# A change to a kernel

A Trainium2 kernel in raw Bass. Each change is traced through the code before it is run; then its result is given, and at the end why.

## The inputs

From the reference program:

~~~python
kernel_name = 'mk_flamingo_gated_d4_seqx_r4_6a131f'
~~~

The reference program's inputs, by name, type and shape:

~~~text
x: float32 [16, 256, 256]
ctx_1024: float32 [16, 256, 256]
mask_BxS2_bk1: bool [16, 256]
g_xattn: float32 [4]
g_ffn: float32 [4]
L0_xattn_Wq: float32 [256, 256]
L0_xattn_Wk: float32 [256, 256]
L0_xattn_Wv: float32 [256, 256]
L0_xattn_Wo: float32 [256, 256]
L0_xattn_lambda_q1: float32 [8]
L0_xattn_lambda_k1: float32 [8]
L0_xattn_lambda_q2: float32 [8]
L0_xattn_lambda_k2: float32 [8]
L0_xattn_subln_w: float32 [16]
L0_ffn_cn_w1: float32 [256, 256]
L0_ffn_cn_b1: float32 [256]
L0_ffn_cn_w2: float32 [256, 128]
L0_ffn_cn_b2: float32 [128]
L0_ffn_cn_w3: float32 [128, 64]
L0_ffn_cn_b3: float32 [64]
L0_ffn_cn_w4: float32 [64, 1]
L0_ffn_cn_b4: float32 [1]
L0_ffn_gc_w1: float32 [256, 128]
L0_ffn_gc_b1: float32 [128]
L0_ffn_gc_w2: float32 [128, 64]
L0_ffn_gc_b2: float32 [64]
L0_ffn_gc_w3: float32 [64, 1]
L0_ffn_gc_b3: float32 [1]
L0_ffn_adaptive_range: float32 [1]
L1_xattn_Wq: float32 [256, 512]
L1_xattn_Wkv: float32 [256, 1024]
L1_xattn_Wo: float32 [512, 256]
L1_xattn_ln_x_g: float32 [256]
L1_xattn_ln_x_b: float32 [256]
L1_xattn_ln_l_g: float32 [256]
L1_xattn_ln_l_b: float32 [256]
L1_xattn_ln_o_g: float32 [256]
L1_xattn_ln_o_b: float32 [256]
L1_ffn_router_w: float32 [256, 8]
L1_ffn_router_b: float32 [8]
L1_ffn_routed_w1: float32 [8, 256, 128]
L1_ffn_routed_w3: float32 [8, 256, 128]
L1_ffn_routed_w2: float32 [8, 128, 256]
L1_ffn_shared_w1: float32 [2, 256, 128]
L1_ffn_shared_w3: float32 [2, 256, 128]
L1_ffn_shared_w2: float32 [2, 128, 256]
L2_xattn_Wq: float32 [256, 256]
L2_xattn_bq: float32 [256]
L2_xattn_Wk: float32 [256, 256]
L2_xattn_bk: float32 [256]
L2_xattn_Wv: float32 [256, 256]
L2_xattn_bv: float32 [256]
L2_xattn_Wo: float32 [256, 256]
L2_xattn_bo: float32 [256]
L2_ffn_q_w: float32 [256, 256]
L2_ffn_q_b: float32 [256]
L2_ffn_k_w: float32 [256, 128]
L2_ffn_k_b: float32 [128]
L2_ffn_v_w: float32 [256, 128]
L2_ffn_v_b: float32 [128]
L2_ffn_o_w: float32 [256, 256]
L2_ffn_o_b: float32 [256]
L2_ffn_router_w: float32 [256, 8]
L2_ffn_router_b: float32 [8]
L2_ffn_w1: float32 [8, 256, 512]
L2_ffn_b1: float32 [8, 512]
L2_ffn_w2: float32 [8, 512, 256]
L2_ffn_b2: float32 [8, 256]
L3_xattn_Wq: float32 [256, 256]
L3_xattn_bq: float32 [256]
L3_xattn_Wk: float32 [256, 256]
L3_xattn_bk: float32 [256]
L3_xattn_Wv: float32 [256, 256]
L3_xattn_bv: float32 [256]
L3_ffn_w1: float32 [1024, 256]
L3_ffn_b1: float32 [1024]
L3_ffn_w2: float32 [256, 1024]
L3_ffn_b2: float32 [256]
~~~

## The kernel

This version passes the check below. Parts that the changes do not touch are left out, as marked.

~~~python
from contextlib import ExitStack
import numpy as np
import concourse.bass as bass
from concourse import mybir
P = 128
BATCH, T, D = 16, 256, 256
SLOTS = 2
PASSES = BATCH // SLOTS
TT = T // P
FC = D // P
EPS = 1e-5
LAMBDA_INIT = 0.8 - 0.6 * float(np.exp(-0.3 * 12))
L1_HEADS, L1_DIM = 8, 64
L1_KEYS = 2 * T
KT = L1_KEYS // P
MOE1, MOE1_ROUTED, MOE1_COLS = 10, 8, 2 * 128 + 2 * 128 + 256
MOE2, MOE2_COLS = 8, 2 * 512 + 4 * 256
STREAM_COLS = 2 * MOE2_COLS
RING1, RING2 = STREAM_COLS // MOE1_COLS, 2
EXPS = 2
RSQRT_MAGIC = float(0x5F3759DF)
MASKED = 3.0e38
ALU = mybir.AluOpType
ACT = mybir.ActivationFunctionType
AX_X = mybir.AxisListType.X
# ... lines 26 to 33 left out
RESIDENT = [
# ... lines 35 to 48 left out
RESIDENT_COLS = sum(n for _, n in RESIDENT)
STAGE = [("sel8q", 256), ("sel8k", 256), ("sel16q", 256), ("sel16k", 256), ("sel1", 1024), ("f3_w2", 2048)]
STAGE_COLS = sum(n for _, n in STAGE)
class HeadPlan:
    def __init__(self, name, heads, dim, v_of, group):
        self.name, self.heads, self.dim, self.v_of = name, heads, dim, v_of
        self.rows = group
        self.per_chunk = P // group if group else 0
        self.per_unit = 2 if group else 1
        self.units = heads // self.per_unit
        self.chunks = heads // self.per_chunk if group else 0
        self.shifts = self.chunks // 4 if group else 1
        self.units_per_item = 4 // self.per_unit if group else 1
        self.items = self.units // self.units_per_item
        self.backs = self.items // 4
    def place(self, h):
        return h // self.per_chunk, self.rows * (h % self.per_chunk)
    def item_starts(self, u):
        return u % self.units_per_item == 0
    def item_ends(self, u):
        return u % self.units_per_item == self.units_per_item - 1
# ... lines 70 to 72 left out
F2 = HeadPlan("f2", 16, 8, lambda h: h, 32)
PLANS = {a.name: a for a in (L0, L1, L2, F2)}
AUG8, AUG16 = 24, 56
SIGNALS = {
# ... lines 77 to 81 left out
    "s_mx": ("l0.max", "l1.max", "l2.max", "f2.max", "l3.max"), "s_qaug": ("l0.shift", "l2.shift", "f2.shift"),
    "s_mT": ("l1.shift", "l3.shift"), "s_P": ("l0.exp", "l1.exp", "l2.exp", "f2.exp"), "s_P3": ("l3.exp",),
    "s_pv": ("l0.pv", "l1.pv", "l2.pv", "f2.pv"), "s_back": ("l0.back", "l1.back", "l2.back", "f2.back"),
    "s_o": ("l0.norm",), "s_aT": ("l0.oT", "l1.oT", "l2.oT", "f2.oT"),
    "s_xadd": ("l0.out", "l1.out", "f1.down", "l2.out", "f2.down", "f2.b2", "l3.pv", "f3.out"),
    "s_gm": ("f0.mean",), "s_gw": ("f0.g3",), "s_g": ("f0.g1", "f0.g2", "f0.g3"), "s_hid": ("f0.h1", "f0.h2", "f0.h3"),
    "s_tht": ("f0.t",), "s_cur": ("f0.turn",), "s_cT": ("f0.cT",),
    "s_kvT": ("l1.cT", "l1.xT"), "s_qz": ("l1.q",), "s_k1": ("l1.kc", "l1.kl"), "s_v1": ("l1.vc", "l1.vl"),
    "s_lg": ("f1.lg", "f2.lg"), "s_top": ("f1.lg", "f2.lg"), "s_act": ("f1.gate", "f2.gate"), "s_silu": ("f1.up",),
    "s_up1": ("f1.up",), "s_gelu2": ("f2.up",), "s_up2": ("f2.up",), "s_w2hi": ("f2.w",), "s_w2": ("f2.w",), "s_xs": ("f2.xs",), "s_gt": ("f2.gate",), "s_cTr": ("f2.cTr",), "s_mla": ("f2.mla",),
    "s_qk3": ("l3.k", "l3.q"), "s_v3": ("l3.v",), "s_hq": ("f3.h",), "s_xfin": ("f3.out",),
}
READ = {
    "ctxT": "s_ctxT", **{n: "s_xnT" for n in SIGNALS["s_xnT"]}, **{n: "s_lo" for n in SIGNALS["s_lo"]},
    "l0.v": "s_v", "l2.v": "s_v", "f2.v": "s_v", **{n: "s_ksp" for n in SIGNALS["s_ksp"]}, **{n: "s_qsp" for n in SIGNALS["s_qsp"]},
    **{n: "s_mx" for n in SIGNALS["s_mx"]}, **{n: "s_qaug" for n in SIGNALS["s_qaug"]}, "l1.shift": "s_mT", "l3.shift": "s_mT",
    **{n: "s_P" for n in SIGNALS["s_P"]}, "l3.exp": "s_P3", **{n: "s_back" for n in SIGNALS["s_back"]},
    **{n: "s_aT" for n in SIGNALS["s_aT"]}, **{n: "s_xadd" for n in SIGNALS["s_xadd"]}, "f0.g1": "s_g", "f0.g2": "s_g", "f0.g3": "s_g",
    "f0.h1": "s_hid", "f0.h2": "s_hid", "f0.h3": "s_hid", "f0.t": "s_tht", "f0.cT": "s_cT", "l1.cT": "s_kvT", "l1.xT": "s_kvT",
# ... lines 101 to 104 left out
def steps_of(s, *names):
    return [(n.split(":")[0], s, int(n.split(":")[1]) if ":" in n else 0) for n in names]
def scores(plan, s):
    n = plan.name
    return [(n + ".max", s, u) for u in range(plan.units)] + [(n + ".shift", s, c) for c in range(plan.shifts)]
def values(plan, s):
    n, steps, backs = plan.name, [], 0
    for u in range(plan.units + 1):
        if u < plan.units:
            steps.append((n + ".exp", s, u))
        if u:
            steps.append((n + ".pv", s, u - 1))
        if u > 1 and (u - 1) // plan.units_per_item // 4 > backs:
            steps.append((n + ".back", s, backs))
            backs += 1
    return steps + [(n + ".back", s, k) for k in range(backs, plan.backs)]
def experts(n, s, count):
    return [(f"{n}.{what}", s, e) for e in range(count) for what in ("up", "down")]
def slot_steps(s):
    cycles = [(f"f0.{n}", s, c) for c in (1, 2) for n in ("cT", "h1", "h2", "h3", "t", "turn")]
    return (
        steps_of(s, "l0.ln", "l0.xT", "l0.q", "l0.qs:0", "l0.qs:1") + scores(L0, s) + values(L0, s)
        + steps_of(s, "l1.init", "l0.norm", "l0.oT", "l0.out", "f0.ln", "f0.xT", "f0.mean", "f0.h1:0", "f0.g1", "f0.h2:0", "f0.g2",
                   "f0.h3:0", "f0.g3", "f0.t:0", "f0.turn:0") + cycles
        + steps_of(s, "f0.add", "l1.ln", "l1.xT", "l1.q", "l1.kl", "l1.vl") + scores(L1, s) + values(L1, s)
        + steps_of(s, "l2.init", "l1.oT", "l1.out", "f1.ln", "f1.xT", "f1.lg", "f1.gate") + experts("f1", s, MOE1)
        + steps_of(s, "l2.ln", "l2.xT", "l2.bias", "l2.q", "l2.qs:0", "l2.qs:1") + scores(L2, s) + values(L2, s)
        + steps_of(s, "f2.init", "l2.oT", "l2.out", "f2.ln", "f2.xT", "f2.hs", "f2.k", "f2.v", "f2.ks:0", "f2.ks:1",
                   "f2.q", "f2.qs:0", "f2.qs:1") + scores(F2, s) + values(F2, s)
        + steps_of(s, "l3.init", "f2.oT", "f2.mla", "f2.xs", "f2.lg", "f2.gate", "f2.cTr", "f2.b2") + experts("f2", s, MOE2)
        + steps_of(s, "l3.ln", "l3.xT", "l3.q", "l3.max", "l3.shift", "l3.exp", "l3.pv", "f3.ln", "f3.xT", "f3.h:0", "f3.h:1",
                   "f3.out"))
def context_steps(s):
    lists = [
        steps_of(s, "l0.init", "ctxT", "l0.k", "l0.v", "l0.ks:0", "l0.ks:1"),
        steps_of(s, "l1.cln", "l1.cT", "l1.kc", "l1.vc"),
        steps_of(s, "l2.k", "l2.v", "l2.ks:0", "l2.ks:1"),
        steps_of(s, "l3.k", "l3.v"),
    ]
    if s == 0:
        lists.append([("f2.w", s, e) for e in range(MOE2)])
    return lists
ORDER = (
    "1017110167107000007007000006000700060660660006000600060600000660060660600600606060006000600666066066"
    "6666066066666066666606666066600026602600000200060660066020068008668666668600000606060600606600606060"
    "6060600000666066606600606006660600606066066066660660660606666606060600660609603660663606066006606063"
    "0066006063066906000609009060600006066066060060606060600006000060060660660666660606006006606066006006"
    "600600006666606066006060606006606006000600606605660666666066060666064666060605A666066506065060650606"
    "506005606056A0660660406660606006600066060060"
)
def in_order():
    lists = [iter(steps) for s in range(SLOTS) for steps in (slot_steps(s), *context_steps(s))]
    return [next(lists[int(n, 16)]) for n in ORDER]
SCHEDULE = in_order()
def numbered(steps):
    return {step: n + 1 for n, step in enumerate(steps)}
def steps_named(*names):
    return [step for step in SCHEDULE if step[0] in names]
COUNT = {sem: numbered(steps_named(*names)) for sem, names in SIGNALS.items()}
COUNT["s_mp"] = numbered([x for x in SCHEDULE if x[0].endswith(".shift") and x[2] == 0])
COUNT["s_oT"] = numbered([x for x in SCHEDULE if x[0].endswith(".pv") and x[0] != "l3.pv" and PLANS[x[0][:2]].item_ends(x[2])])
ITEM = numbered([x for x in SCHEDULE if x[0].endswith(".pv") and x[0] != "l3.pv" and PLANS[x[0][:2]].item_starts(x[2])])
UNIT_STEPS = steps_named(*READ)
UNIT = numbered(UNIT_STEPS)
BEFORE = {"l1": L0, "l2": L1, "f2": L2, "l3": F2}
def build(nc, x_in, ctx_in, mask_in, resident_in, stage_in, moe1_in, moe2_in, out):
    with ExitStack() as ctx:
        def sb(name, shape, dt=F32):
            return ctx.enter_context(nc.sbuf_tensor(name, shape, dt))
        def sem(name):
            return ctx.enter_context(nc.semaphore(name))
# ... lines 176 to 180 left out
        def mat(name, k):
            return W_[name].rearrange("p (k n) -> p k n", k=k)
# ... lines 183 to 192 left out
        def over(name, shape):
            return nc.alloc_sbuf_tensor_at(name, shape, F32R, offset=nc.sbuf_base - int(np.prod(shape[1:])) * 4)
        stream = sb("stream", [P, STREAM_COLS])
        stream_lo = over("stream_lo", [P, STREAM_COLS])
# ... lines 197 to 207 left out
        def per_slot(name, shape, dt=F32):
            return [sb(f"{name}{s}", shape, dt) for s in range(SLOTS)]
        def shared(name, shape, dt, name2, shape2):
            first, second = [], []
            for s in range(SLOTS):
                first.append(sb(f"{name}{s}", shape, dt))
                n = int(np.prod(shape[1:])) * 4
                second.append(nc.alloc_sbuf_tensor_at(f"{name2}{s}", shape2, F32, offset=nc.sbuf_base - n))
            return first, second
# ... lines 217 to 224 left out
        qsp, qz = shared("qsp", [P, 8, T], F32R, "qz", [P, L1_HEADS, T])
        ksp, k1 = shared("ksp", [P, 8, T], F32R, "k1", [P, 4, L1_KEYS])
        va = per_slot("va", [P, KT * L1_HEADS * (L1_DIM + 1)])
# ... lines 228 to 234 left out
        mT = per_slot("mT", [P, T], BF16)
        gate = per_slot("gate", [P, TT, 8])
        rms = per_slot("rms", [P, 32])
        gsm = per_slot("gsm", [P, 64])
        b2q, b2h = W_["f3_b2"], tmp[:, 0:D // 2].bitcast(F16)
        l1g, l1b, l2bo = W_["lno_g"], W_["lno_b"], W_["l2_bo"]
        wbank = [ctx.enter_context(nc.psum_tensor(f"w{i}", [P, 1024], F32)) for i in range(3)]
        obank = [ctx.enter_context(nc.psum_tensor(f"o{i}", [P, 512], F32)) for i in range(2)]
        s_res = sem("s_res")
        s_stage = sem("s_stage")
        s_setup = sem("s_setup")
        s_setup_act = sem("s_setup_act")
        s_pass_end = sem("s_pass_end")
        s_go = sem("s_go")
        s_out = sem("s_out")
        S = {n: sem(n) for n in (*COUNT, "s_wfull", "s_dve", "s_pool", "s_x0", "s_x1", "s_cx0", "s_cx1",
                                 *(f"s_moe1_{n}" for n in range(RING1)), *(f"s_moe2_{n}" for n in range(RING2)))}
        s_x, s_cx = [S["s_x0"], S["s_x1"]], [S["s_cx0"], S["s_cx1"]]
        def after(name, step, s, u=0):
            return S[name], COUNT[name][step, s, u]
        def full(eng, step, s, u=0):
            eng.wait_ge(S["s_wfull"], UNIT[step, s, u])
            return wbank[(UNIT[step, s, u] - 1) % 3]
        def by_heads(plan, s):
            return va[s][:, 0:1024].rearrange("p (k h d) -> p k h d", k=TT, h=16)
        def by_heads1(s):
            return va[s][:, :].rearrange("p (k h d) -> p k h d", k=KT, h=L1_HEADS)
        def tokens(buf, chunks=FC):
            return buf[:, 0:TT * chunks * P].rearrange("p (t c) -> p t c", t=TT)
        def spread_views(plan, buf, w, j):
            c = plan.shifts
            to = buf[:, 0:4 * c, :].rearrange("p (c j b) t -> p c j b t", c=c, j=2)[:, :, j]
            frm = w[:, :].rearrange("p (b c t) -> p c b t", b=2, c=2)[:, 0:c]
            return to, frm
        def expert1(e):
            w = stream[:, e % RING1 * MOE1_COLS:(e % RING1 + 1) * MOE1_COLS]
            return (w[:, 0:256].rearrange("p (k n) -> p k n", k=FC), w[:, 256:512].rearrange("p (k n) -> p k n", k=FC),
                    w[:, 512:768].rearrange("p (k n) -> p k n", k=1))
        def expert2(e):
            cols = slice(e % RING2 * MOE2_COLS, (e % RING2 + 1) * MOE2_COLS)
            return ksp[e % RING2][:, :, :].rearrange("p a t -> p (a t)"), stream_lo[:, cols], stream[:, cols]
        def first_and_second(w):
            return w[:, 0:1024].rearrange("p (k n) -> p k n", k=FC), w[:, 1024:2048].rearrange("p (k n) -> p k n", k=4)
        block = ctx.enter_context(nc.Block())
        def pass_end(eng, i):
            eng.drain().then_inc(s_pass_end, 1)
            eng.wait_ge(s_go, i + 1)
        @block.tensor
        def _(pe):
            ident = W_["ident"]
            def take(step, s, u=0):
                n = UNIT[step, s, u] - 1
                if n >= 3:
                    last = UNIT_STEPS[n - 3]
                    pe.wait_ge(*after(READ[last[0]], *last))
                return wbank[n % 3]
            def filled(mm):
                mm.then_inc(S["s_wfull"], 1)
            def transpose_tokens(w, n_chunks, cols_of):
                for c in range(n_chunks):
                    for tt in range(TT):
                        mm = pe.transpose(w[:, c * T + tt * P:c * T + tt * P + P], cols_of(tt, c), ident)
                return mm
            def transpose_features(w, src, n_chunks=FC):
                return transpose_tokens(w, n_chunks, lambda tt, c: src[:, tt, c * P:(c + 1) * P])
            def by_features(w, weight, act, m0, ms, col0=0):
                for j in range(ms):
                    for k in range(FC):
                        mm = pe.matmul(w[:, col0 + j * T:col0 + j * T + T],
                                       weight[:, k, (m0 + j) * P:(m0 + j + 1) * P], act[:, k, :],
                                       start=(k == 0), stop=(k == FC - 1))
                return mm
            def by_tokens(w, act, weight, n, kc, tiles=TT, stride=None):
                for tt in range(tiles):
                    o = tt * (stride or n)
                    for k in range(kc):
                        mm = pe.matmul(w[:, o:o + n], act[:, k, tt * P:(tt + 1) * P], weight[:, k, :],
                                       start=(k == 0), stop=(k == kc - 1))
                return mm
# ... lines 314 to 412 left out
            def values_by_exps(plan, s, u):
# ... lines 414 to 418 left out
                if u == 0:
                    if plan is L1:
                        pe.wait_ge(*after("s_v1", "l1.vc", s))
                    pe.wait_ge(*(after("s_v1", "l1.vl", s) if plan is L1 else after("s_v", st + ".v", s)))
                pe.wait_ge(*after("s_P", st + ".exp", s, u))
                o = obank[i % 2]
                if plan is L1:
# ... lines 426 to 437 left out
            def back(plan, s, k):
                w = take(plan.name + ".back", s, k)
                pe.wait_ge(*after("s_oT", plan.name + ".pv", s, (4 * k + 4) * plan.units_per_item - 1))
                m = L1_DIM + 1 if plan is L1 else P
                for i in range(4):
                    for tt in range(TT):
                        mm = pe.transpose(w[:, i * T + tt * P:i * T + tt * P + m],
                                          oth[s][0:m, i, tt * P:(tt + 1) * P], ident[0:m, 0:m])
                filled(mm)
# ... lines 447 to 491 left out
            def ffn_1(what, s, e):
                w1, w3, w2 = expert1(e)
                w = take("f1." + what, s, e)
                if what == "lg":
                    pe.wait_ge(*after("s_xnT", "f1.xT", s))
                    filled(by_tokens(w, xnT[s], mat("r1_w", FC), 8, FC))
                elif what == "up":
# ... lines 499 to 501 left out
                else:
                    pe.wait_ge(*after("s_up1", "f1.up", s, e))
                    filled(by_tokens(w, oth[s][:, 1:2, :], w2, D, 1))
            def ffn_2(what, s, e):
# ... lines 506 to 511 left out
                elif what == "lg":
                    pe.wait_ge(*after("s_mla", "f2.mla", s))
                    mm = by_tokens(w, xnT[s], mat("r2_w", FC), 8, FC)
                elif what == "cTr":
                    pe.wait_ge(*after("s_gt", "f2.gate", s))
                    for tt in range(TT):
                        mm = pe.transpose(w[0:8, tt * P:(tt + 1) * P], gate[s][:, tt, :], ident)
                elif what == "b2":
                    pe.wait_ge(*after("s_cTr", "f2.cTr", s))
                    for tt in range(TT):
                        mm = pe.matmul(w[:, tt * D:(tt + 1) * D], kvT[s][0:8, 1, tt * P:(tt + 1) * P], W_["f2_b2"][0:8, :],
                                       start=True, stop=True)
                elif what == "up":
                    pe.wait_ge(*after("s_w2", "f2.w", 0, e))
                    pe.wait_ge(*after("s_xs", "f2.xs", s))
                    hi, lo = (first_and_second(p)[0] for p in expert2(e)[0:2])
                    xhi, xlo = qsp[s][:, 4:6, :], qsp[s][:, 6:8, :]
                    for j in range(4):
                        parts = [(wt, a, k) for wt, a in ((hi, xhi), (lo, xhi), (hi, xlo)) for k in range(FC)]
                        for n, (wt, a, k) in enumerate(parts):
                            mm = pe.matmul(w[:, j * T:(j + 1) * T], wt[:, k, j * P:(j + 1) * P], a[:, k, :],
                                           start=(n == 0), stop=(n == len(parts) - 1))
                else:
                    pe.wait_ge(*after("s_up2", "f2.up", s, e))
                    hi, lo = (first_and_second(p)[1] for p in expert2(e)[0:2])
                    for tt in range(TT):
                        parts = [(a, wt, k) for a, wt in ((ob_hi[s], hi), (oth_lo[s], hi), (ob_hi[s], lo)) for k in range(4)]
                        for n, (a, wt, k) in enumerate(parts):
                            mm = pe.matmul(w[:, tt * D:(tt + 1) * D], a[:, k, tt * P:(tt + 1) * P], wt[:, k, :],
                                           start=(n == 0), stop=(n == len(parts) - 1))
                filled(mm)
            def layer_3(what, s):
# ... lines 544 to 565 left out
                else:
                    pe.wait_ge(*after("s_P3", "l3.exp", s))
                    pe.wait_ge(*after("s_v3", "l3.v", s))
                    v3 = va[s][:, 0:TT * (D + 1)].rearrange("p (k n) -> p k n", k=TT)
                    mm = by_tokens(w, oth[s][:, 0:2, :], v3, D + 1, TT, stride=512)
                filled(mm)
            def ffn_3(what, s, c):
                w = take("f3." + what, s, c)
                if what == "h":
                    pe.wait_ge(*after("s_xnT", "f3.xT", s))
                    filled(by_features(w, mat("f3_w1", FC), xnT[s], 4 * c, 4))
                else:
                    pe.wait_ge(*after("s_hq", "f3.h", s, 1))
                    hq = ob[s][:, 0:512].bitcast(FP8).rearrange("p (m t) -> p m t", m=8)
                    filled(by_tokens(w, hq, w2q, D, 8))
# ... lines 581 to 617 left out
        def _(act):
            act.wait_ge(s_res, 16)
            for j, (name, a) in enumerate((("g_x", 0), ("g_f", 4))):
                act.activation(tg[:, a:a + 4], W_[name], ACT.Tanh).then_inc(s_setup_act, 1)
            act.wait_ge(s_setup, 2)
            act.activation(nlam[:, 2:4], nlam[:, 0:2], ACT.Exp).then_inc(s_setup_act, 1)
            act.wait_ge(s_setup, 3)
            def evac(out_ap, in_ap, sig):
                act.activation(out_ap, in_ap, ACT.Copy).then_inc(S[sig], 1)
            def chunks_of(w, n=FC):
                return w[:, 0:n * T].rearrange("p (c t) -> p c t", c=n)
            def biased(dst, w, bias, n, func=ACT.Identity, **more):
                for c in range(n):
                    h = act.activation(dst[:, c, :], w[:, c * T:(c + 1) * T], func, bias=bias[:, c:c + 1], **more)
                return h
# ... lines 633 to 658 left out
            def exps(plan, s, u):
                w = full(act, plan.name + ".exp", s, u)
                n = COUNT["s_P"][plan.name + ".exp", s, u] - 1
                if n >= EXPS:
                    act.wait_ge(S["s_pv"], n - EXPS + 1)
                scale = {"l0": 8 ** -0.5, "l1": 1.0 / L1_DIM, "l2": 0.25, "f2": 8 ** -0.5}[plan.name]
                act.activation(pt[:, n % EXPS, :], w[:, :], ACT.Exp, scale=scale).then_inc(S["s_P"], 1)
            def keep_item(plan, s, u):
                i = u // plan.units_per_item
                if i >= 4:
                    full(act, plan.name + ".back", s, i // 4 - 1)
                act.wait_ge(*after("s_pv", plan.name + ".pv", s, u))
                m = L1_DIM + 1 if plan is L1 else P
                bank = obank[(COUNT["s_oT"][plan.name + ".pv", s, u] - 1) % 2]
                evac(oth[s][0:m, i % 4, :], bank[0:m, 0:T], "s_oT")
            with act.Fori(0, PASSES) as it:
                for step, s, u in SCHEDULE:
# ... lines 676 to 697 left out
                    elif step == "f0.g3":
                        act.wait_ge(*after("s_g", "f0.g2", s))
                        act.activation(qz[s][0:64, 4, 0:P], onesf[0:64, :], ACT.Copy, scale=gsm[s][0:64, 3:4]).then_inc(S["s_gw"], 1)
                        w = full(act, step, s)
                        act.activation(gsm[s][:, 4:5], w[:, 0:1], ACT.Tanh, scale=0.5, bias=halfb[:, 1:2]).then_inc(S["s_g"], 1)
# ... lines 703 to 737 left out
                    elif step == "f1.gate":
                        act.wait_ge(*after("s_top", "f1.lg", s))
                        act.activation(gsm[s][:, 4:6], gsm[s][:, 2:4], ACT.Tanh, scale=0.5).then_inc(S["s_act"], 1)
                    elif step == "f1.up":
                        w = full(act, step, s, u)
                        act.activation(oth[s][:, 0, :], w[:, 0:T], ACT.Silu).then_inc(S["s_silu"], 1)
                    elif step == "f2.mla":
                        biased(xnT[s], full(act, step, s), W_["f2_ob"], FC).then_inc(S["s_mla"], 1)
                    elif step == "f2.gate":
                        act.wait_ge(*after("s_top", "f2.lg", s))
# ... lines 748 to 751 left out
                    elif step == "f2.up":
                        biased(oth[s], full(act, step, s, u), W_["f2_b1"][:, 4 * u:4 * u + 4], 4, ACT.Gelu).then_inc(S["s_gelu2"], 1)
                    elif step in ("l3.q", "l3.k"):
                        o = 0 if what == "q" else 2
# ... lines 756 to 765 left out
        def _(dve):
            chain = [0]
            def link(ins):
                chain[0] += 1
                ins.then_inc(S["s_dve"], 1)
                dve.wait_ge(S["s_dve"], chain[0])
            def signal(ins, name, step, s, u=0):
                ins.then_inc(S[name], 1)
                dve.wait_ge(*after(name, step, s, u))
            def stats_of(src, to):
                for tt in range(TT):
                    h = dve.bn_stats(stats[:, tt, :], src(tt))
                link(h)
                for tt in range(TT):
                    h = dve.bn_aggr(to[:, tt, :], stats[:, tt, :])
                return h
            def rsqrt(v, y):
                t = nt[:, 0:v.shape[-1]]
                link(dve.tensor_scalar(y.bitcast(I32), v.bitcast(I32), -0.5, RSQRT_MAGIC, ALU.mult, ALU.add))
                for _ in range(3):
                    link(dve.scalar_tensor_tensor(t, y, -0.5, y, ALU.mult, ALU.mult))
                    link(dve.tensor_tensor(t, t, v, ALU.mult))
                    link(dve.scalar_tensor_tensor(y, t, 1.5, y, ALU.add, ALU.mult))
# ... lines 789 to 804 left out
            def add_to_x(step, s, u, gate_ap, stride=D):
                w = full(dve, step, s, u)
                for tt in range(TT):
                    h = dve.scalar_tensor_tensor(x[s][:, tt, :], w[:, tt * stride:tt * stride + D], gate_ap(tt), x[s][:, tt, :],
                                                 ALU.mult, ALU.add)
                signal(h, "s_xadd", step, s, u)
            def spread_attention(plan, what, s, u):
# ... lines 812 to 837 left out
                elif what == "shift":
                    if u == 0:
                        dve.wait_ge(*after("s_mx", st + ".max", s, plan.units - 1))
                        m, hb = mx[s][:, :, 0:plan.heads], hib[:, :, 0:plan.heads]
                        aug = AUG8 if plan.rows == 32 else AUG16
# ... lines 843 to 846 left out
                        link(dve.tensor_scalar(g[:, :, :, aug], hb, -1.0, None, ALU.mult))
                        dve.tensor_tensor(g[:, :, :, aug + 1], hb, m, ALU.subtract).then_inc(S["s_mp"], 1)
                    w = full(dve, st + ".shift", s, u)
                    q = qsp[s][:, 4 * u:4 * u + 4, :]
                    dve.tensor_tensor(q, q.bitcast(F32), w[:, :].rearrange("p (c t) -> p c t", t=T), ALU.add).then_inc(S["s_qaug"], 1)
            def turn_maxima(step, s, heads, at):
                m, hb = mx[s][:, :, 0:heads], hib[:, :, 0:heads]
                link(dve.tensor_copy(hb, m))
                link(dve.tensor_scalar(mp1[:, :, at:at + heads], hb, -1.0, None, ALU.mult))
                dve.tensor_tensor(mp1[:, :, at + heads:at + 2 * heads], hb, m, ALU.subtract).then_inc(S["s_mp"], 1)
                w = full(dve, step, s)
                dve.tensor_copy(mT[s][:, :], w[:, 0:T]).then_inc(S["s_mT"], 1)
# ... lines 859 to 910 left out
            def out1(s):
                w = full(dve, "l1.out", s)
                y = tmp[:, :].rearrange("p (t c) -> p t c", t=TT)
                h = normalise(y, w[:, 0:TT * D].rearrange("p (t c) -> p t c", t=TT))
                signal(h, "s_xadd", "l1.out", s)
                link(dve.tensor_tensor(y, y, l1g.unsqueeze(1).to_broadcast([P, TT, D]), ALU.mult))
                link(dve.tensor_tensor(y, y, l1b.unsqueeze(1).to_broadcast([P, TT, D]), ALU.add))
                link(dve.tensor_tensor(x[s][:, :, :], x[s][:, :, :], y, ALU.add))
# ... lines 919 to 932 left out
            def gate1(s):
                g = gsm[s]
                at = g[:, 60:64]
                dve.wait_ge(*after("s_act", "f1.gate", s))
                dve.tensor_scalar(g[:, 6:8], g[:, 4:6], 0.5, 0.5, ALU.mult, ALU.add)
                link(dve.tensor_scalar(g[:, 8:10], g[:, 4:6], -0.5, 0.5, ALU.mult, ALU.add))
# ... lines 939 to 946 left out
            def gate2(s):
                g = gsm[s]
                at, ex = g[:, 60:64], g[:, 16:32].rearrange("p (t n) -> p t n", t=TT)
                second = g[:, 32:48].rearrange("p (t n) -> p t n", t=TT)
                dve.wait_ge(*after("s_act", "f2.gate", s))
                for tt in range(TT):
                    dve.tensor_scalar(gate[s][:, tt, :], W_["iota8"], at[:, 2 * tt:2 * tt + 1], None, ALU.is_equal)
# ... lines 954 to 973 left out
            def once(ins):
                count[0] += 1
                ins.then_inc(setup_chain, 1)
                dve.wait_ge(setup_chain, count[0])
# ... lines 978 to 997 left out
            dve.tensor_scalar(l2bo, W_["l2_bo"], tg[:, 2:3], None, ALU.mult).then_inc(s_setup, 1)
            dve.wait_ge(s_setup, 2)
            dve.wait_ge(s_setup_act, 3)
            once(dve.tensor_tensor(nlam[:, 0:1], nlam[:, 3:4], nlam[:, 2:3], ALU.subtract))
            dve.tensor_scalar(nlam[:, 0:1], nlam[:, 0:1], LAMBDA_INIT, None, ALU.subtract).then_inc(s_setup, 1)
            dve.wait_ge(s_setup, 3)
            with dve.Fori(0, PASSES) as it:
                for step, s, u in SCHEDULE:
                    stage, what = step.split(".") if "." in step else (step, "")
                    if what == "ln":
                        if stage == "l0":
                            dve.wait_ge(s_x[s], 32)
                            dve.tensor_scalar(maskb[s][:, :], mrow[s][:, :], 1.0, MASKED, ALU.subtract, ALU.mult)
                        signal(normalise(xt[s], x[s], stage == "l1"), "s_xt", step, s)
                    elif step in ("l2.v", "f2.v") or stage in ("l0", "l2", "f2") and what in ("k", "q", "max", "shift"):
# ... lines 1013 to 1042 left out
                    elif step == "l1.shift":
                        dve.wait_ge(*after("s_mx", "l1.max", s, L1.units - 1))
                        turn_maxima(step, s, L1_HEADS, 0)
                    elif step == "l1.out":
                        out1(s)
                    elif step == "f1.lg":
                        g = gsm[s]
                        top = top_two(step, s, g[:, 16:32].rearrange("p (t n) -> p t n", t=TT), "r1_b")
                        dve.tensor_tensor(g[:, 2:4], top[:, :, 0], top[:, :, 1], ALU.subtract).then_inc(S["s_top"], 1)
                    elif step == "f1.gate":
                        gate1(s)
                    elif step == "f1.up":
                        w = full(dve, step, s, u)
                        dve.wait_ge(*after("s_silu", step, s, u))
                        dve.tensor_tensor(oth[s][:, 1, :], w[:, 512:512 + T], oth[s][:, 0, :], ALU.mult).then_inc(S["s_up1"], 1)
                    elif step == "f1.down":
                        r = u - (MOE1 - MOE1_ROUTED)
# ... lines 1060 to 1065 left out
                    elif step == "f2.lg":
                        lg = gsm[s][:, 0:16].rearrange("p (t n) -> p t n", t=TT)
                        top = top_two(step, s, lg, "r2_b")
                        dve.tensor_tensor(lg, lg, top[:, :, 0:1].to_broadcast([P, TT, 8]), ALU.subtract).then_inc(S["s_top"], 1)
                    elif step == "f2.gate":
                        gate2(s)
                    elif step == "f2.b2":
                        w = full(dve, step, s)
                        signal(dve.tensor_tensor(x[s][:, :, :], x[s][:, :, :], w[:, 0:512].rearrange("p (t c) -> p t c", t=TT), ALU.add),
                               "s_xadd", step, s)
                    elif step == "f2.xs":
                        dve.wait_ge(*after("s_mla", "f2.mla", s))
                        link(dve.tensor_copy(qsp[s][:, 4:6, :], xnT[s][:, :, :]))
                        dve.tensor_tensor(qsp[s][:, 6:8, :], xnT[s][:, :, :], qsp[s][:, 4:6, :].bitcast(F32), ALU.subtract)\
                           .then_inc(S["s_xs"], 1)
                    elif step == "f2.w":
                        hi, _, w = expert2(u)
                        dve.wait_ge(S[f"s_moe2_{u % RING2}"], 16 * (u // RING2 + 1))
                        if u < RING2:
                            full(dve, "f2.exp", u, F2.units - 1)
                        else:
                            full(dve, "f2.down", 0, u - RING2)
                            full(dve, "f2.down", 1, u - RING2)
                        dve.tensor_copy(hi, w).then_inc(S["s_w2hi"], 1)
                    elif step == "f2.up":
                        dve.wait_ge(*after("s_gelu2", step, s, u))
                        link(dve.tensor_copy(ob_hi[s][:, :, :], oth[s][:, :, :]))
                        dve.tensor_tensor(oth_lo[s][:, :, :], oth[s][:, :, :], ob_hi[s][:, :, :].bitcast(F32), ALU.subtract).then_inc(S["s_up2"], 1)
                    elif step == "f2.down":
                        add_to_x(step, s, u, lambda tt: gate[s][:, tt, u:u + 1])
                    elif step == "l3.v":
                        w = full(dve, step, s)
# ... lines 1098 to 1121 left out
        def _(pool):
            chain = [0]
            def link(ins):
                chain[0] += 1
                ins.then_inc(S["s_pool"], 1)
                pool.wait_ge(S["s_pool"], chain[0])
            def zeros_and_ones(st, s):
                if st in BEFORE:
                    pool.wait_ge(*after("s_pv", BEFORE[st].name + ".pv", s, BEFORE[st].units - 1))
                if st == "l1":
                    ones = by_heads1(s)[:, :, :, L1_DIM:]
                elif st == "l3":
                    ones = va[s][:, 0:TT * (D + 1)].rearrange("p (k n) -> p k n", k=TT)[:, :, D:]
                else:
                    dd = 8 if st == "f2" else 16
                    v = by_heads(PLANS[st], s)
                    link(pool.memset(v[:, :, :, dd:32], 0.0))
                    ones = v[:, :, :, dd:dd + 1]
                pool.memset(ones, 1.0).then_inc(S["s_vinit"], 1)
            pool.wait_ge(s_setup, 3)
            with pool.Fori(0, PASSES) as it:
                for step, s, u in SCHEDULE:
                    stage, what = step.split(".") if "." in step else (step, "")
                    if what == "init":
                        zeros_and_ones(stage, s)
                    elif step == "l0.norm":
                        o = ob[s][:, 0:512].rearrange("p (n d) -> p n d", d=16)
                        pool.wait_ge(*after("s_ms", step, s))
                        link(pool.tensor_tensor(o, o, rms[s][:, :].unsqueeze(2).to_broadcast([P, 32, 16]), ALU.mult))
                        pool.tensor_tensor(o, o, subw[:, :].unsqueeze(1).to_broadcast([P, 32, 16]), ALU.mult).then_inc(S["s_o"], 1)
                    elif step == "f2.w":
                        hi, lo, w = expert2(u)
                        pool.wait_ge(*after("s_w2hi", step, s, u))
                        pool.tensor_tensor(lo, w, hi.bitcast(F32), ALU.subtract).then_inc(S["s_w2"], 1)
                    elif step == "l2.bias":
                        pool.wait_ge(*after("s_xt", "l2.ln", s))
                        pool.tensor_tensor(x[s][:, :, :], x[s][:, :, :], l2bo.unsqueeze(1).to_broadcast([P, TT, D]), ALU.add)\
                            .then_inc(S["s_xb"], 1)
                pass_end(pool, it)
        @block.sync
        def _(sp):
            sp.dma_start(res[:, :], resident_in).then_inc(s_res, 16)
            sp.dma_start(stream[:, :], stage_in).then_inc(s_stage, 16)
            sp.wait_ge(s_res, 16)
            sp.wait_ge(s_setup, 1)
            sp.sem_inc(s_out, 16 * SLOTS)
            with sp.Fori(0, PASSES) as it:
                def element(ap, s):
                    return ap[bass.ds(it * SLOTS + s, 1)]
                def used(step, e):
                    full(sp, step, 0, e)
                    full(sp, step, 1, e)
                for s in range(SLOTS):
                    sp.dma_start(cx[s][:, :, :], element(ctx_in, s).rearrange("o (t p) c -> p (o t) c", p=P)).then_inc(s_cx[s], 16)
                sp.wait_ge(s_out, 16 * SLOTS)
                sp.sem_clear(s_out)
                for s in range(SLOTS):
                    sp.dma_start(x[s][:, :, :], element(x_in, s).rearrange("o (t p) c -> p (o t) c", p=P)).then_inc(s_x[s], 16)
                    sp.dma_start(mrow[s][:, :], element(mask_in, s)).then_inc(s_x[s], 16)
                for e in range(MOE1):
                    n = e % RING1
                    if e >= RING1:
                        used("f1.down", e - RING1)
                    sp.dma_start(stream[:, n * MOE1_COLS:(n + 1) * MOE1_COLS], moe1_in[e]).then_inc(S[f"s_moe1_{n}"], 16)
                for e in range(MOE2):
                    n = e % RING2
                    if e >= RING2:
                        used("f2.down", e - RING2)
                    else:
                        used("f1.down", max(f for f in range(MOE1) if f % RING1 * MOE1_COLS < (n + 1) * MOE2_COLS
                                            and (f % RING1 + 1) * MOE1_COLS > n * MOE2_COLS))
                    sp.dma_start(stream[:, n * MOE2_COLS:(n + 1) * MOE2_COLS], moe2_in[e]).then_inc(S[f"s_moe2_{n}"], 16)
                for s in range(SLOTS):
                    sp.wait_ge(*after("s_xfin", "f3.out", s))
                    sp.dma_start(element(out, s).rearrange("o (t p) c -> p (o t) c", p=P), x[s][:, :, :]).then_inc(s_out, 16)
                sp.wait_ge(s_pass_end, 4)
                for q in (*S.values(), s_pass_end):
                    sp.sem_clear(q)
                sp.sem_inc(s_go, 1)
            sp.wait_ge(s_out, 16 * SLOTS)
def _columns(w):
    k = w.shape[0] // P
    return np.ascontiguousarray(w.reshape(k, P, -1).transpose(1, 0, 2)).reshape(P, -1)
def _column(b):
    return np.ascontiguousarray(b.reshape(-1, P).T)
def _rows(v):
    return np.broadcast_to(v.reshape(1, -1), (P, v.size))
def _padded(w):
    out = np.zeros((P, w.shape[1]), np.float32)
    out[:w.shape[0]] = w
    return out
def _select(rows, dim, parts):
    m = np.zeros((32, P), np.float32)
    for g in range(P // rows):
        for part in parts:
            for d in range(dim):
                m[dim * g + d, rows * g + part * dim + d] = 1.0
    return np.tile(m, (4, 1))
# ... lines 1220 to 1259 left out
def _stage(a):
    sel1 = np.zeros((P, L1_HEADS, P), np.float32)
    for h in range(L1_HEADS):
        sel1[[h, L1_HEADS + h], h] = 1.0
    parts = []
    for rows, dim in ((32, 8), (64, 16)):
        parts += [_select(rows, dim, (0, 1)), _select(rows, dim, (2,)), _select(rows, dim, (0, 2)), _select(rows, dim, (1,))]
    return np.concatenate(parts + [sel1.reshape(P, -1), _columns(a["L3_ffn_w2"].T)], axis=1)
def _moe1(a):
    out = []
    for kind, n in (("shared", MOE1 - MOE1_ROUTED), ("routed", MOE1_ROUTED)):
        for e in range(n):
            out.append(np.concatenate([_columns(a[f"L1_ffn_{kind}_w1"][e]), _columns(a[f"L1_ffn_{kind}_w3"][e]),
                                       a[f"L1_ffn_{kind}_w2"][e]], axis=1))
    return np.stack(out)
def _moe2(a):
    return np.stack([np.concatenate([_columns(a["L2_ffn_w1"][e]), _columns(a["L2_ffn_w2"][e])], axis=1) for e in range(MOE2)])
def kernel(**inputs):
# ... lines 1278 to 1287 left out
    for name, v in arrays.items():
        v = np.ascontiguousarray(v)
        feed[f"in_{name}_dram"] = v
        args.append(nc.dram_tensor(f"in_{name}_dram", v.shape, _mybir.dt.from_np(v.dtype), kind="ExternalInput").ap())
    args.append(nc.dram_tensor("out_0_dram", (BATCH, T, D), F32, kind="ExternalOutput").ap())
# ... lines 1293 to 1296 left out
~~~

## The check

Each version is built for the chip and then run in the instruction-level simulator with its race detector on. The run must end, and the outputs must be finite and agree with the reference within bounds. A version can fail by a data race, a semaphore race, a deadlock, NaN or inf, wrong values, a read of memory that it has not written, or a refusal by the build. The simulator fills memory that was never written with NaN and refuses most reads of bytes that still belong to an earlier tile.

## Change 1, to the kernel above

~~~diff
--- before.py
+++ after.py
@@ -88,7 +88,7 @@
     "s_tht": ("f0.t",), "s_cur": ("f0.turn",), "s_cT": ("f0.cT",),
     "s_kvT": ("l1.cT", "l1.xT"), "s_qz": ("l1.q",), "s_k1": ("l1.kc", "l1.kl"), "s_v1": ("l1.vc", "l1.vl"),
     "s_lg": ("f1.lg", "f2.lg"), "s_top": ("f1.lg", "f2.lg"), "s_act": ("f1.gate", "f2.gate"), "s_silu": ("f1.up",),
-    "s_up1": ("f1.up",), "s_gelu2": ("f2.up",), "s_up2": ("f2.up",), "s_w2hi": ("f2.w",), "s_w2": ("f2.w",), "s_xs": ("f2.xs",), "s_gt": ("f2.gate",), "s_cTr": ("f2.cTr",), "s_mla": ("f2.mla",),
+    "s_up1": ("f1.up",), "s_gelu2": ("f2.up",), "s_up2": ("f2.up",), "s_xs": ("f2.xs",), "s_gt": ("f2.gate",), "s_cTr": ("f2.cTr",), "s_mla": ("f2.mla",),
     "s_qk3": ("l3.k", "l3.q"), "s_v3": ("l3.v",), "s_hq": ("f3.h",), "s_xfin": ("f3.out",),
 }
 READ = {
@@ -141,16 +141,14 @@
         steps_of(s, "l2.k", "l2.v", "l2.ks:0", "l2.ks:1"),
         steps_of(s, "l3.k", "l3.v"),
     ]
-    if s == 0:
-        lists.append([("f2.w", s, e) for e in range(MOE2)])
     return lists
 ORDER = (
-    "1017110167107000007007000006000700060660660006000600060600000660060660600600606060006000600666066066"
-    "6666066066666066666606666066600026602600000200060660066020068008668666668600000606060600606600606060"
-    "6060600000666066606600606006660600606066066066660660660606666606060600660609603660663606066006606063"
-    "0066006063066906000609009060600006066066060060606060600006000060060660660666660606006006606066006006"
-    "600600006666606066006060606006606006000600606605660666666066060666064666060605A666066506065060650606"
-    "506005606056A0660660406660606006600066060060"
+    "1016110156106000006006000005000600050550550005000500050500000550050550500500505050005000500555055055"
+    "5555055055555055555505555055500025502500000200050550055020057007557555557500000505050500505500505050"
+    "5050500000555055505500505005550500505055055055550550550505555505050500550508503550553505055005505053"
+    "0055005053055805000508008050500005055055050050505050500005000050050550550555550505005005505055005005"
+    "5005000055555050550050505050055050050005005055055055555505505055505455505050955505505050505050505005"
+    "050590550550405550505005500055050050"
 )
 def in_order():
     lists = [iter(steps) for s in range(SLOTS) for steps in (slot_steps(s), *context_steps(s))]
@@ -240,7 +238,12 @@
         l1g, l1b, l2bo = W_["lno_g"], W_["lno_b"], W_["l2_bo"]
         wbank = [ctx.enter_context(nc.psum_tensor(f"w{i}", [P, 1024], F32)) for i in range(3)]
         obank = [ctx.enter_context(nc.psum_tensor(f"o{i}", [P, 512], F32)) for i in range(2)]
+        split = nc.dram_tensor("split", (MOE2, 2, P, MOE2_COLS), F32, kind="Internal").ap()
         s_res = sem("s_res")
+        s_raw = [sem("s_raw0"), sem("s_raw1")]
+        s_split_hi = sem("s_split_hi")
+        s_split_lo = sem("s_split_lo")
+        s_kept = [sem("s_kept0"), sem("s_kept1")]
         s_stage = sem("s_stage")
         s_setup = sem("s_setup")
         s_setup_act = sem("s_setup_act")
@@ -272,7 +275,10 @@
                     w[:, 512:768].rearrange("p (k n) -> p k n", k=1))
         def expert2(e):
             cols = slice(e % RING2 * MOE2_COLS, (e % RING2 + 1) * MOE2_COLS)
-            return ksp[e % RING2][:, :, :].rearrange("p a t -> p (a t)"), stream_lo[:, cols], stream[:, cols]
+            return ksp[e % RING2][:, :, :].rearrange("p a t -> p (a t)"), stream_lo[:, cols]
+        def split_buffers(e):
+            i = e % 2
+            return (va[i][:, 0:MOE2_COLS], ksp[i][:, :, :].rearrange("p a t -> p (a t)"), qsp[i][:, :, :].rearrange("p a t -> p (a t)"))
         def first_and_second(w):
             return w[:, 0:1024].rearrange("p (k n) -> p k n", k=FC), w[:, 1024:2048].rearrange("p (k n) -> p k n", k=4)
         block = ctx.enter_context(nc.Block())
@@ -522,9 +528,9 @@
                         mm = pe.matmul(w[:, tt * D:(tt + 1) * D], kvT[s][0:8, 1, tt * P:(tt + 1) * P], W_["f2_b2"][0:8, :],
                                        start=True, stop=True)
                 elif what == "up":
-                    pe.wait_ge(*after("s_w2", "f2.w", 0, e))
+                    pe.wait_ge(S[f"s_moe2_{e % RING2}"], 32 * (e // RING2 + 1))
                     pe.wait_ge(*after("s_xs", "f2.xs", s))
-                    hi, lo = (first_and_second(p)[0] for p in expert2(e)[0:2])
+                    hi, lo = (first_and_second(p)[0] for p in expert2(e))
                     xhi, xlo = qsp[s][:, 4:6, :], qsp[s][:, 6:8, :]
                     for j in range(4):
                         parts = [(wt, a, k) for wt, a in ((hi, xhi), (lo, xhi), (hi, xlo)) for k in range(FC)]
@@ -533,7 +539,7 @@
                                            start=(n == 0), stop=(n == len(parts) - 1))
                 else:
                     pe.wait_ge(*after("s_up2", "f2.up", s, e))
-                    hi, lo = (first_and_second(p)[1] for p in expert2(e)[0:2])
+                    hi, lo = (first_and_second(p)[1] for p in expert2(e))
                     for tt in range(TT):
                         parts = [(a, wt, k) for a, wt in ((ob_hi[s], hi), (oth_lo[s], hi), (ob_hi[s], lo)) for k in range(4)]
                         for n, (a, wt, k) in enumerate(parts):
@@ -621,6 +627,14 @@
                 act.activation(tg[:, a:a + 4], W_[name], ACT.Tanh).then_inc(s_setup_act, 1)
             act.wait_ge(s_setup, 2)
             act.activation(nlam[:, 2:4], nlam[:, 0:2], ACT.Exp).then_inc(s_setup_act, 1)
+            for e in range(MOE2):
+                raw, hi, _ = split_buffers(e)
+                act.wait_ge(s_raw[e % 2], 16 * (e // 2 + 1))
+                if e >= 2:
+                    act.wait_ge(s_kept[e % 2], 32 * (e // 2))
+                act.activation(hi, raw, ACT.Copy).then_inc(s_split_hi, 1)
+            for n in range(2):
+                act.wait_ge(s_kept[n], 32 * (MOE2 // 2))
             act.wait_ge(s_setup, 3)
             def evac(out_ap, in_ap, sig):
                 act.activation(out_ap, in_ap, ACT.Copy).then_inc(S[sig], 1)
@@ -1001,6 +1015,12 @@
             once(dve.tensor_tensor(nlam[:, 0:1], nlam[:, 3:4], nlam[:, 2:3], ALU.subtract))
             dve.tensor_scalar(nlam[:, 0:1], nlam[:, 0:1], LAMBDA_INIT, None, ALU.subtract).then_inc(s_setup, 1)
             dve.wait_ge(s_setup, 3)
+            for e in range(MOE2):
+                raw, hi, lo = split_buffers(e)
+                dve.wait_ge(s_split_hi, e + 1)
+                if e >= 2:
+                    dve.wait_ge(s_kept[e % 2], 32 * (e // 2))
+                dve.tensor_tensor(lo, raw, hi.bitcast(F32), ALU.subtract).then_inc(s_split_lo, 1)
             with dve.Fori(0, PASSES) as it:
                 for step, s, u in SCHEDULE:
                     stage, what = step.split(".") if "." in step else (step, "")
@@ -1078,15 +1098,6 @@
                         link(dve.tensor_copy(qsp[s][:, 4:6, :], xnT[s][:, :, :]))
                         dve.tensor_tensor(qsp[s][:, 6:8, :], xnT[s][:, :, :], qsp[s][:, 4:6, :].bitcast(F32), ALU.subtract)\
                            .then_inc(S["s_xs"], 1)
-                    elif step == "f2.w":
-                        hi, _, w = expert2(u)
-                        dve.wait_ge(S[f"s_moe2_{u % RING2}"], 16 * (u // RING2 + 1))
-                        if u < RING2:
-                            full(dve, "f2.exp", u, F2.units - 1)
-                        else:
-                            full(dve, "f2.down", 0, u - RING2)
-                            full(dve, "f2.down", 1, u - RING2)
-                        dve.tensor_copy(hi, w).then_inc(S["s_w2hi"], 1)
                     elif step == "f2.up":
                         dve.wait_ge(*after("s_gelu2", step, s, u))
                         link(dve.tensor_copy(ob_hi[s][:, :, :], oth[s][:, :, :]))
@@ -1139,6 +1150,7 @@
                     ones = v[:, :, :, dd:dd + 1]
                 pool.memset(ones, 1.0).then_inc(S["s_vinit"], 1)
             pool.wait_ge(s_setup, 3)
+            pool.wait_ge(s_split_lo, MOE2)
             with pool.Fori(0, PASSES) as it:
                 for step, s, u in SCHEDULE:
                     stage, what = step.split(".") if "." in step else (step, "")
@@ -1149,10 +1161,6 @@
                         pool.wait_ge(*after("s_ms", step, s))
                         link(pool.tensor_tensor(o, o, rms[s][:, :].unsqueeze(2).to_broadcast([P, 32, 16]), ALU.mult))
                         pool.tensor_tensor(o, o, subw[:, :].unsqueeze(1).to_broadcast([P, 32, 16]), ALU.mult).then_inc(S["s_o"], 1)
-                    elif step == "f2.w":
-                        hi, lo, w = expert2(u)
-                        pool.wait_ge(*after("s_w2hi", step, s, u))
-                        pool.tensor_tensor(lo, w, hi.bitcast(F32), ALU.subtract).then_inc(S["s_w2"], 1)
                     elif step == "l2.bias":
                         pool.wait_ge(*after("s_xt", "l2.ln", s))
                         pool.tensor_tensor(x[s][:, :, :], x[s][:, :, :], l2bo.unsqueeze(1).to_broadcast([P, TT, D]), ALU.add)\
@@ -1162,6 +1170,20 @@
         def _(sp):
             sp.dma_start(res[:, :], resident_in).then_inc(s_res, 16)
             sp.dma_start(stream[:, :], stage_in).then_inc(s_stage, 16)
+            for e in range(MOE2):
+                if e >= 2:
+                    hi, lo = split_buffers(e)[1:]
+                    sp.wait_ge(s_split_lo, e - 1)
+                    sp.dma_start(split[e - 2, 0], hi.bitcast(F32)).then_inc(s_kept[e % 2], 16)
+                    sp.dma_start(split[e - 2, 1], lo.bitcast(F32)).then_inc(s_kept[e % 2], 16)
+                sp.dma_start(split_buffers(e)[0], moe2_in[e]).then_inc(s_raw[e % 2], 16)
+            for e in (MOE2 - 2, MOE2 - 1):
+                hi, lo = split_buffers(e)[1:]
+                sp.wait_ge(s_split_lo, e + 1)
+                sp.dma_start(split[e, 0], hi.bitcast(F32)).then_inc(s_kept[e % 2], 16)
+                sp.dma_start(split[e, 1], lo.bitcast(F32)).then_inc(s_kept[e % 2], 16)
+            for n in range(2):
+                sp.wait_ge(s_kept[n], 32 * (MOE2 // 2))
             sp.wait_ge(s_res, 16)
             sp.wait_ge(s_setup, 1)
             sp.sem_inc(s_out, 16 * SLOTS)
@@ -1190,7 +1212,11 @@
                     else:
                         used("f1.down", max(f for f in range(MOE1) if f % RING1 * MOE1_COLS < (n + 1) * MOE2_COLS
                                             and (f % RING1 + 1) * MOE1_COLS > n * MOE2_COLS))
-                    sp.dma_start(stream[:, n * MOE2_COLS:(n + 1) * MOE2_COLS], moe2_in[e]).then_inc(S[f"s_moe2_{n}"], 16)
+                    hi, lo = expert2(e)
+                    sp.dma_start(lo.bitcast(F32), split[e, 1]).then_inc(S[f"s_moe2_{n}"], 16)
+                    if e < RING2:
+                        full(sp, "f2.exp", e, F2.units - 1)
+                    sp.dma_start(hi.bitcast(F32), split[e, 0]).then_inc(S[f"s_moe2_{n}"], 16)
                 for s in range(SLOTS):
                     sp.wait_ge(*after("s_xfin", "f3.out", s))
                     sp.dma_start(element(out, s).rearrange("o (t p) c -> p (o t) c", p=P), x[s][:, :, :]).then_inc(s_out, 16)
~~~

### Trace

1. The hunks, in order.
 - `SIGNALS` loses `s_w2hi` and `s_w2`.
 - `context_steps` loses the `f2.w` list, and `ORDER` is renumbered.
 - `build` gains a DRAM tensor `split` (8, 2, 128, 2048) and semaphores `s_raw` (two), `s_split_hi`, `s_split_lo`, `s_kept` (two).
 - `expert2` returns hi and lo only. `split_buffers` maps raw to `va`, hi to `ksp`, lo to `qsp`.
 - PE "up" waits on `s_moe2_{e % RING2}` at 32 per use.
 - ACT and DVE gain a setup loop of eight experts, and their `f2.w` branches go (DVE and Pool).
 - Pool waits `s_split_lo`.
 - SP gains the split DMAs, and its per-pass expert load becomes two DMAs.

2. Renumbering. The old lists were 0 slot 0, 1–4 its contexts, 5 `f2.w`, 6 slot 1, 7–A its contexts. The new ones are 0, 1–4, 5, 6–9. So each old 5 must vanish, 6 becomes 5, and 7, 8, 9, A drop by one.
 The start `1017110167107` becomes `1016110156106`. The stretch `606605660666666` becomes `50550` then `550555555`, with the 5 dropped. `060605A666066506065` becomes `05050` `9555055` `0505`. The relative order of the remaining steps is the old one, so `UNIT` and bank numbers keep their meaning, because `f2.w` is in neither `READ` nor a PE step.

3. Does any surviving line need the lost names? The printed users of `s_w2hi` and `s_w2` were the two `f2.w` branches and the PE wait, all replaced. `expert2(e)[0:2]` became `expert2(e)` in both places.

4. Setup loop, trips e=0 and 1. SP issues raw 0 into `va[0]` and raw 1 into `va[1]`, each on its own semaphore. ACT waits `s_raw[0]` ≥ 16 and writes `ksp[0]`; `s_split_hi`=1. DVE waits 1 and writes `qsp[0]` from `va[0]` and `ksp[0]`; `s_split_lo`=1.
 DVE does not wait `s_raw` itself, but ACT's increment comes after its own wait on it.

5. Trip e=2. SP waits `s_split_lo` ≥ 1, stores `ksp[0]` and `qsp[0]` to `split[0]` and loads raw 2 into `va[0]`. Is `va[0]` free? ACT's read preceded `s_split_hi`=1 and DVE's read preceded `s_split_lo`=1, so yes.
 ACT waits `s_raw[0]` ≥ 32 and `s_kept[0]` ≥ 32, so both stores have landed before `ksp[0]` is rewritten. DVE's read of the old hi came before those stores. DVE waits the same 32 before rewriting `qsp[0]`.

6. Could 32 on `s_kept[0]` be met by other increments? The Trainium skill's DMA page warns that two DMAs on one semaphore can fill a count early. Here the wait is for the sum of both, and the next pair (`split[2]`) is issued only after `s_split_lo` ≥ 3, which follows DVE's wait of 32. The same argument holds at e=6 with 96. The raw count holds as well, since raw e follows the consumption of raw e-2.

7. Last trips. At e=7 SP waits `s_split_lo` ≥ 6 and stores `split[5]`. The tail waits 7 and 8 and stores 6 and 7. Then `s_kept` reaches 4·32 = 128 on each, equal to `32 * (MOE2 // 2)`. All of `split` is written and landed before the pass loop reads it.

8. Does the setup deadlock? DVE enters its loop after `s_setup` 3, which needs `s_setup_act` 3, and ACT's third increment (the `Exp`) stands before ACT's loop. ACT's wait for `s_setup` 3 follows its loop, and DVE meets that without ACT's loop. SP has already issued `res` and `stage_in`. No cycle shows in printed lines; part of DVE setup is left out.

9. First pass against the setup buffers. Pool's `l0.init` writes `va`; `pool.wait_ge(s_split_lo, MOE2)` puts it after the last raw read. DVE does not wait the last `s_kept` before it writes `qsp`. Can `l0.ks` overtake the stores of experts 6 and 7?
 DVE's `l0.ln` waits `s_x[s]` ≥ 32, and that DMA is issued after SP's waits for 128. Its later spreads stand behind it. ACT waits 128 itself.
 `va` has 4·8·65 = 2080 columns, so 2048 fit; `ksp` and `qsp` are 8·256 = 2048.

10. Are zeros or ones laid down once and now dirtied? `va` gets its memsets per pass in `zeros_and_ones`. `ksp` already took expert weights every pass. `qsp` shares bytes with `qz`; for L0 and F2 it is rewritten in a pass, and nothing printed relies on a setup value there.

11. Per-pass loads. `stream_lo` is placed at `nc.sbuf_base` minus its size right after `stream`, so it covers the same bytes, and lo formerly replaced the raw weights in place. Now lo arrives there by DMA, after the same `used` waits. For n=0 the overlapping ring slots 0, 1, 2 give f=7; for n=1 slots 2, 3, 4 give f=9.

12. hi into `ksp[e % 2]`. For e=0 and 1, `full(sp, "f2.exp", e, F2.units - 1)` waits for slot e's last score matmul; the TensorE page states that matmuls complete in program order, so earlier readers of `ksp` are done. For e ≥ 2, `used("f2.down", e - 2)` covers both slots' reads of the old hi.

13. PE's wait. For e=0 both DMAs bring `s_moe2_0` to 32. Expert 2's lo is issued after both slots' `f2.down` 0, hence after both PE waits at 32. At e=6 the value is 128. SP clears only after `s_pass_end` 4, PE's drain included.

14. Does SP's order stall PE? hi(1) needs slot 1's last `f2.exp`, and PE's slot 0 "up" 1 needs hi(1). The old chain had the same dependency through DVE, and the slot order is unchanged. lo(1) behind hi(0) needs only slot 0's `f2.exp`, which precedes its "up" 0. lo(2) needs "down" 0 of both slots, again as before.

15. Removed waits. DVE no longer waits on `f2.exp` or `f2.down` inside `f2.w`. `f2.xs` overwrites `qsp[s][:, 4:8]`, but it waits `s_mla`, whose PE unit stands behind the F2 scores. `f2.up` waits `s_gelu2`, and `f2.down` uses `full`. None leaned on the removed waits.

16. Legality. ACT Copy and DVE subtract act on SBUF. The DMAs view hi and lo as `F32` on both sides, so no cast is asked of the SP queue, which the DMA page limits to GpSimd. The bytes were rounded to `F32R` when written, and a copy keeps them. Whether the builder objects to a matmul operand filled by an `F32` DMA is not shown, and the Trainium skill does not say.
 Values match the old arithmetic: hi is the rounded weight and lo the rounded remainder.

17. Forecast. No fault was found. The riskiest new access is the hi DMA into `ksp`, closed by `full(sp, "f2.exp", e, F2.units - 1)` and the `used` waits; next is the reuse of `qsp` and `ksp` at the first pass, closed by `dve.wait_ge(s_x[s], 32)` behind SP's `s_kept` waits. A pass is expected, with a build refusal over `F32R` operands or an unseen setup use of `va` as the remaining doubt.

Verdict before the run: it passes the check (chance of passing: 80 in 100).

### Result

The version passed the check. It also gave the right result on a Trainium2 chip.

## Why change 1 passed

A near version failed with a data race:

~~~text
RaceCondition: Single-core race (core 0)
WRITE(va0) without proper synchronization with prior op READ(va0) which is Activation instruction #4, but this WRITE is only synchronized with Activation instructions through #3.
Prior Instruction I-3685 : ACT Activation wait:S[s_raw0]>=16 out=[dt.float32r@ksp0_set:[[2048, 128], [1, 2048]]] in=[dt.float32@va0_set:[[2080, 128], [1, 2048]], 0, 1, 0] func=ActivationFunctionType.Copy  update:S[s_split_hi]++1
Current Instruction I-6330 :  PL Memset out=[dt.float32@va0_set+16:[[2080, 128], [32, 32], [1, 16]]] mode=Const constant=0  update:S[s_pool]++1
~~~

From that version to this one:

~~~diff
--- before.py
+++ after.py
@@ -634,4 +634,6 @@
                     act.wait_ge(s_kept[e % 2], 32 * (e // 2))
                 act.activation(hi, raw, ACT.Copy).then_inc(s_split_hi, 1)
+            for n in range(2):
+                act.wait_ge(s_kept[n], 32 * (MOE2 // 2))
             act.wait_ge(s_setup, 3)
             def evac(out_ap, in_ap, sig):
@@ -1149,4 +1151,5 @@
                 pool.memset(ones, 1.0).then_inc(S["s_vinit"], 1)
             pool.wait_ge(s_setup, 3)
+            pool.wait_ge(s_split_lo, MOE2)
             with pool.Fori(0, PASSES) as it:
                 for step, s, u in SCHEDULE:
~~~

The likeliest place to break was the reuse of `va`, `ksp` and `qsp` when the first pass begins, because the new setup loop uses them as scratch.

The near version shows it. Its two differences are ACT's final `s_kept` waits and Pool's `pool.wait_ge(s_split_lo, MOE2)`. Without the latter, Pool entered its loop on `s_setup` ≥ 3 alone. That count follows `s_setup_act` 3, which covers ACT's two Tanh and one Exp: "Activation instructions through #3". ACT's fourth, the Copy of expert 0 reading `va0`, was unordered with the memset of `l0.init`; the message's `+16` and run of 16 are `v[:, :, :, dd:32]` with `dd` = 16.

Here Pool waits for `s_split_lo` = 8. DVE's eighth subtract waits `s_split_hi` ≥ 8, so all eight ACT reads and DVE's own reads of the raw weights are over.

The deciding rule, from the code and the message: a wait orders only what precedes the increments it counts. ACT's added waits hold it until all stores of `ksp` and `qsp` have landed; no run shows their effect alone (not run). DVE is held by `s_x[s]` ≥ 32, since SP issues that DMA after its waits for 128.

The trace in hindsight. Step 9 decided it. It placed Pool's `l0.init` behind `pool.wait_ge(s_split_lo, MOE2)`, which is the line whose absence raced, and it found DVE's cover in `s_x[s]` ≥ 32.

The recounts hold: 128 per `s_kept`, 96 at e=6, f=7 and f=9, and the `ORDER` stretches without the old 5.

The result settles the doubt of step 16, an `F32R` matmul operand filled by an `F32` DMA, and the doubt over a setup use of `va`. Steps 8 and 10 leaned on left-out setup and L1 lines, and the run bears them out. Step 17 ranked the hi DMA first and the reuse of `qsp` and `ksp` next, and did not list Pool's reuse of `va`, which is what raced in the near version.

To carry over. When a new setup phase borrows buffers that the main loop owns, check for each engine that writes them first in the loop which wait covers the setup's last reads, including DMA stores. An older setup semaphore covers only the instructions before its own increments.
